# A change to a kernel

A Trainium2 kernel in raw Bass. Each change is traced through the code before it is run; then its result is given, and at the end why.

## The inputs

From the reference program:

~~~python
kernel_name = 'mk_conv_preact_d4_conv_nchw128_r2_8325ff'
~~~

The reference program's inputs, by name, type and shape:

~~~text
x: float32 [4, 64, 48, 48]
L0_conv_dw_w: float32 [64, 1, 3, 3]
L0_conv_dw_b: float32 [64]
L0_conv_ln_g: float32 [64]
L0_conv_ln_b: float32 [64]
L0_conv_w_off: float32 [64, 72]
L0_conv_b_off: float32 [72]
L0_conv_w_mask: float32 [64, 36]
L0_conv_b_mask: float32 [36]
L0_conv_w_in: float32 [64, 64]
L0_conv_b_in: float32 [64]
L0_conv_w_out: float32 [64, 64]
L0_conv_b_out: float32 [64]
L0_conv_bn_g: float32 [64]
L0_conv_bn_b: float32 [64]
L0_conv_bn_mean: float32 [64]
L0_conv_bn_var: float32 [64]
L1_conv_off_w0: float32 [18, 64, 3, 3]
L1_conv_off_b0: float32 [18]
L1_conv_dw0: float32 [64, 64, 3, 3]
L1_conv_db0: float32 [64]
L1_conv_off_w1: float32 [18, 64, 3, 3]
L1_conv_off_b1: float32 [18]
L1_conv_dw1: float32 [64, 64, 3, 3]
L1_conv_db1: float32 [64]
L1_conv_wg_w1: float32 [8, 128]
L1_conv_wg_b1: float32 [8]
L1_conv_wg_w2: float32 [2, 8]
L1_conv_wg_b2: float32 [2]
L1_conv_gp_w1: float32 [32, 64]
L1_conv_gp_b1: float32 [32]
L1_conv_gp_w2: float32 [32, 32]
L1_conv_gp_b2: float32 [32]
L1_conv_gp_w3: float32 [64, 32]
L1_conv_gp_b3: float32 [64]
L1_conv_cr_w: float32 [64, 64]
L1_conv_cr_b: float32 [64]
L2_conv_w1: float32 [32, 64]
L2_conv_b1: float32 [32]
L2_conv_a1: float32 []
L2_conv_w2: float32 [32, 64]
L2_conv_b2: float32 [32]
L2_conv_a2: float32 []
L2_conv_wa: float32 [64, 64]
L2_conv_ba: float32 [64]
L2_conv_aa: float32 []
L3_conv_W1: float32 [32, 64]
L3_conv_b1: float32 [32]
L3_conv_W2: float32 [36864, 32]
L3_conv_b2: float32 [36864]
~~~

## The kernel

This version passes the check below. Parts that the changes do not touch are left out, as marked.

~~~python
import concourse.bass as bass
from concourse import mybir
from contextlib import ExitStack, contextmanager
F32 = mybir.dt.float32
U32 = mybir.dt.uint32
ALU = mybir.AluOpType
ACT = mybir.ActivationFunctionType
AX = mybir.AxisListType
NB, C, HH, WW = 4, 64, 48, 48
PIX = HH * WW
COLS = 2 * PIX
PT = 128
TPI = PIX // PT
# ... lines 14 to 17 left out
IH, IW = 4, 6
WH, WX = IH + 6, IW + 6
# ... lines 20 to 23 left out
CH = ROWS * WW
CPI = HH // ROWS
TPC = CH // PT
# ... lines 27 to 31 left out
HID = 32
# ... lines 33 to 43 left out
        before, self.off, self.n = self.n, self.n + i * per, 0
# ... lines 45 to 55 left out
def load_stage(nc, k):
# ... lines 57 to 81 left out
    for h in range(2):
        r = slice(64 * h, 64 * h + 64)
# ... lines 84 to 92 left out
    with nc.Block() as block:
# ... lines 94 to 102 left out
        def _(pool):
# ... lines 104 to 107 left out
            pool.memset(k["ones"][:, :], 1.0).then_inc(cleared, 1)
            pool.wait_ge(cleared, 1)
    return loads
def vector_setup(nc, k):
    ctx = k["ctx"]
    steps = signal(k, "setup_steps")
    rooted = signal(k, "bn_rooted")
    with nc.Block() as block:
# ... lines 116 to 120 left out
        def _(v):
            step = Chain(v, steps)
# ... lines 123 to 129 left out
            step(v.reciprocal(bn[:, 1:2], bn[:, 0:1]))
# ... lines 131 to 134 left out
def group_norm(nc, k, tag, padded, loads=()):
    ctx = k["ctx"]
    x, xn, xp, st = k["x"], k["xn"], k["xp"], k["stats"]
    ps = k["psum"]
    sums = signal(k, tag + "_sums")
# ... lines 140 to 145 left out
    steps = signal(k, tag + "_steps")
    loaded = signal(k, tag + "_loaded")
    x3 = x[:, :].rearrange("p (b n) -> p b n", b=2)
    with nc.Block() as block:
        @block.vector
        def _(v):
            step = Chain(v, steps)
            v.tensor_reduce(st[:, 0:2], x3, AX.X, ALU.add).then_inc(sums, 1)
# ... lines 154 to 157 left out
            step(v.reciprocal(st[:, 10:12], st[:, 8:10]))
# ... lines 159 to 162 left out
        def _(pe):
            pe.wait_ge(sums, 1)
# ... lines 165 to 168 left out
        def _(act):
# ... lines 170 to 175 left out
            if padded:
                for b in range(2):
                    act.wait_ge(normed, b + 1)
                    act.activation(xp[:, b, 1:HH + 1, 1:WW + 1],
                                   xn[:, PIX * b:PIX * b + PIX].rearrange("p (y x) -> p y x", y=HH), ACT.Copy)
# ... lines 181 to 189 left out
def offsets0(nc, k, om):
    ctx, ps, xp, xn = k["ctx"], k["psum"], k["xp"], k["xn"]
# ... lines 192 to 194 left out
    S = {n: signal(k, "off0_" + n) for n in
         ("conv_ps", "conv", "mean_ps", "cent", "sq", "var_ps", "root", "z", "gelu", "om_ps", "om",
          "proj_ps", "proj", "steps", "cleared")}
# ... lines 198 to 205 left out
    with nc.Block() as block:
        @block.tensor
        def _(pe):
# ... lines 209 to 214 left out
            def chunk(b2, r, after):
# ... lines 216 to 229 left out
                for t in range(TPC):
                    mm = pe.matmul(p_om[:, t, 0:2 * OM], gel[:, PT * t:PT * t + PT], k["wom"][:, :],
# ... lines 232 to 260 left out
        def _(v):
            step = Chain(v, S["steps"])
            for b2 in range(2):
                with v.Fori(0, CPI) as r, step.body(r, 1, CPI):
# ... lines 265 to 268 left out
                    step(v.reciprocal(inv, root))
# ... lines 270 to 279 left out
def window_counts(nc, k, om):
    ctx, ps, st = k["ctx"], k["psum"], k["small"]
    S = {n: signal(k, "wide_" + n) for n in ("top", "turned", "steps", "flag")}
    with nc.Block() as block:
        @block.vector
        def _(v):
            step = Chain(v, S["steps"])
# ... lines 287 to 296 left out
def window_weights(nc, k, om, hp, hn, A, parts, rest, tmp):
    ctx = k["ctx"]
    S = {n: signal(k, "ww_" + n) for n in
         ("shifted", "exped", "steps", "hats", "ready", "prod", "used", "a", "part", "cleared")}
# ... lines 301 to 315 left out
    POOLED = (1, 4, 7)
    with nc.Block() as block:
        @block.scalar
        def _(act):
# ... lines 320 to 323 left out
            for q in range(3):
                for u in range(W):
                    act.wait_ge(S["a"], 1 + (W * (q - 1) + u + 1 if q else 0))
                    act.activation(parts[:, :, u, q, :, :], by_row((A, rest, A)[q], u), ACT.Copy)\
# ... lines 328 to 339 left out
        def _(v):
            step = Chain(v, S["steps"])
# ... lines 342 to 348 left out
            step(v.reciprocal(top, top))
# ... lines 350 to 355 left out
            own = [q for q in range(9) if q not in POOLED]
            for n in range(9):
                q = own[n - (n + 1) // 3] if n % 3 != 2 else POOLED[n // 3]
# ... lines 359 to 370 left out
                elif n % 3 == 2:
# ... lines 372 to 381 left out
def window_taps(nc, k, parts, att, pr, tail):
    ps, xq, x = k["psum"], k["xproj"], k["x"]
    BF = mybir.dt.bfloat16
    S = {n: signal(k, "wt_" + n) for n in
         ("turned", "at", "spread", "prod", "sum1", "sum2", "acc", "gated", "gate", "added")}
# ... lines 387 to 402 left out
    with nc.Block() as block:
        @block.gpsimd
        def _(pool):
            def chunk(b2, r, n, first, last):
# ... lines 407 to 414 left out
        def _(act):
            def keep(n, u):
                act.wait_ge(S["turned"], n * W + (u + 1))
                act.activation(att[0:R, CH * u:CH * u + CH], p_t[u % 2], ACT.Copy).then_inc(S["at"], 1)
            def gate(n):
                act.wait_ge(S["acc"], n * W + 2 * W)
                act.wait_ge(S["added"], n + 1)
# ... lines 422 to 424 left out
            def chunk(b2, r, n, first, last):
                for u in range(W):
# ... lines 427 to 429 left out
                    if u == 1 and not first:
# ... lines 431 to 436 left out
        def _(pe):
            def turn(n, u):
                pe.wait_ge(S["at"], n * W + (u if u else 1))
                for t in range(TPC):
                    mm = pe.transpose(p_t[u % 2][:, PT * t:PT * t + PT],
                                      flat[:, bass.ds(n * (TPC * W * R) + (t * W * R + u * R), R)], k["identb"][:, :])
                mm.then_inc(S["turned"], 1)
            def gather_sums(n, u):
# ... lines 445 to 449 left out
                pe.matmul(p_y, k["wout"][:, :], prod[u][4], start=False, stop=(u == W - 1)).then_inc(S["acc"], 1)
            def chunk(b2, r, n, first, last):
                for u in range(W):
# ... lines 453 to 461 left out
                    elif not first:
                        gather_sums(n - 1, u + 3)
            pe.sem_inc(S["added"], 1)
# ... lines 465 to 473 left out
        def _(v_):
            def finish(n):
# ... lines 476 to 479 left out
                v_.tensor_tensor(xs, xs, yb[0], ALU.add).then_inc(S["added"], 1)
            def chunk(b2, r, n, first, last):
                for u in range(W):
                    v_.wait_ge(S["acc"], n * W + (u + 1))
# ... lines 484 to 489 left out
                    if u == 2 and not first:
                        finish(n - 1)
            v_.sem_inc(S["acc"], W)
            walk(v_, chunk)
            finish(2 * CPI - 1)
def pixels_out(nc, k, tag, window, buf, loads=()):
    ps = k["psum"]
# ... lines 497 to 501 left out
    S = {n: signal(k, tag + "_" + n) for n in ("xs", "turned", "pp", "stored0", "stored1", "loaded", "xs0")}
# ... lines 503 to 507 left out
    with nc.Block() as block:
# ... lines 509 to 532 left out
        def _(act):
            for b2, r, n, par in turns(act):
                act.wait_ge(S["turned"], n + 2)
                act.wait_ge(S[f"stored{par}"], (n + (1 - par)) * 16)
                act.activation(pp[par], p_x[par], ACT.Copy).then_inc(S["pp"], 1)
# ... lines 538 to 554 left out
def quads(nc, k, tag, groups):
    ctx = k["ctx"]
    A = k["arena"]
# ... lines 558 to 571 left out
    with nc.Block() as block:
# ... lines 573 to 581 left out
        def _(act):
            for bb in range(2):
# ... lines 584 to 586 left out
                copy(act, lambda o, i: act.activation(o, i, ACT.Copy), 1).then_inc(spread, 1)
# ... lines 588 to 612 left out
def places(nc, k, tag, om, base, goff, idx, frac, ns, xfirst, tmp, mask):
    ctx = k["ctx"]
    steps = signal(k, tag + "_steps")
# ... lines 616 to 620 left out
    with nc.Block() as block:
        @block.vector
        def _(v):
            step = Chain(v, steps)
            if mask is not None:
# ... lines 626 to 633 left out
                step(v.reciprocal(top, top))
# ... lines 635 to 653 left out
            for b2 in range(2):
                for h in range(2):
# ... lines 656 to 658 left out
                    v.scalar_tensor_tensor(dst, src, float(G if mask is not None else 1), gb, ALU.mult, ALU.add)
            v.memset(idx[:, M:M + 2, :], 0)
        if mask is not None:
# ... lines 662 to 666 left out
def sample(nc, k, tag, idx, frac, mask, ns, xfirst, row, first):
    ctx, ps = k["ctx"], k["psum"]
    A = k["arena"]
    gat = [A[:, ns * row * i:ns * row * (i + 1)].rearrange("p (s n) -> p s n", s=ns) for i in range(2)]
    at = 2 * ns * row
    w4 = A[:, at:at + 2 * ns * 4].rearrange("p (h s q) -> p h s q", h=2, q=4)
    at += 8 * ns
    S = {n: signal(k, f"{tag}_{n}") for n in
         ("idx0", "idx1", "got0", "got1", "turn", "summed0", "summed1", "turned", "turned_sb",
          "taken", "prod", "act", "add", "steps", "steps_act")}
    stage = k["istage"]
    table = k["tab"].rearrange("r (i n) -> (r i) n", n=row)
    sumw = 128 if first else ns * C
    n_sum = 1 if first else 2
    acc = A[:, at:at + n_sum * sumw].rearrange("p (u n) -> p u n", u=n_sum)
    at += n_sum * sumw
    turned = A[:, at:at + (128 if first else TAPS * 128)]
    at += 128 if first else TAPS * 128
# ... lines 685 to 687 left out
    with nc.Block() as block:
# ... lines 689 to 701 left out
        def _(v):
            step = Chain(v, S["steps"])
# ... lines 704 to 707 left out
            with v.Fori(0, NT) as i, step.body(i, per, NT):
                f4 = frac[:, bass.ds(i * 2, 2), :].rearrange("p t (s a) -> p t s a", a=2)
                wy, wx = (f4[:, :, :, 1], f4[:, :, :, 0]) if xfirst else (f4[:, :, :, 0], f4[:, :, :, 1])
                m = mask[:, bass.ds(i * 2, 2), :] if first else k["ones"][:, 0:1].unsqueeze(2).to_broadcast([128, 2, ns])
# ... lines 712 to 718 left out
                for h in range(2):
# ... lines 720 to 722 left out
                    n = row // 4
# ... lines 724 to 726 left out
                    if first:
                        if h == 0:
                            v.wait_ge(S["taken"], i + 1)
                        v.tensor_reduce(
                            acc[:, 0, 64 * h:64 * h + 64].rearrange("p (g n) -> p g n", g=G),
                            gat[h].rearrange("p (g s) (q n) -> p g n (s q)", g=G, n=n), AX.X, ALU.add)\
                            .then_inc(S[f"summed{h}"], 1)
                    else:
                        v.wait_ge(S["taken"], i * 2 + h + 1)
                        v.tensor_reduce(acc[:, h, :].rearrange("p (s n) -> p s n", n=C),
                                        gat[h].rearrange("p s (q n) -> p s n q", n=n), AX.X, ALU.add)\
                            .then_inc(S[f"summed{h}"], 1)
                if first:
                    v.wait_ge(S["act"], i + 1)
                    xs = k["x"][:, bass.ds(i * PT, PT)]
                    v.tensor_tensor(yb[:, 0:128], yb[:, 0:128], yb[:, 128:256], ALU.mult).then_inc(S["prod"], 1)
                    v.wait_ge(S["prod"], i + 1)
                    v.tensor_tensor(xs, xs, yb[:, 0:128], ALU.add).then_inc(S["add"], 1)
        if first:
            @block.tensor
            def _(pe):
                pe.sem_inc(S["taken"], 1)
                with pe.Fori(0, NT) as i:
                    pe.wait_ge(S["summed0"], i + 2)
                    pe.wait_ge(S["summed1"], i + 2)
                    pe.transpose(ps[:, 0:128], acc[:, 0, :], k["ident"][:, :]).then_inc(S["taken"], 1)
# ... lines 753 to 756 left out
            def _(act):
                act.sem_inc(S["add"], 1)
                with act.Fori(0, NT) as i:
                    act.wait_ge(S["taken"], i + 2)
                    act.activation(turned, ps[:, 0:128], ACT.Copy).then_inc(S["turned_sb"], 1)
# ... lines 762 to 767 left out
        else:
            sc = k["sc"]
            @block.tensor
            def _(pe):
                pe.sem_inc(S["taken"], 2)
                with pe.Fori(0, NT) as i:
                    for h in range(2):
                        n = i * 2 + h + 1
                        pe.wait_ge(S[f"summed{h}"], i + 2)
                        for m in range(TAPS):
                            mm = pe.transpose(ps[:, 128 * m:128 * m + 128], acc[:, h, 128 * m:128 * m + 128],
# ... lines 779 to 786 left out
            def _(act):
                with act.Fori(0, NT) as i:
                    for h in range(2):
                        n = i * 2 + h + 1
                        act.wait_ge(S["taken"], n + 2)
                        act.activation(turned, ps[:, 0:TAPS * 128], ACT.Copy).then_inc(S["turned_sb"], 1)
                        act.wait_ge(S["prod"], n)
                        act.activation(sc[:, h, bass.ds(i * PT, PT)], ps[:, 2048:2176], ACT.Identity,
# ... lines 795 to 798 left out
def offsets1(nc, k, raw, o3, w):
    ps, xp = k["psum"], k["xp"]
    NP = CPI // 2
# ... lines 802 to 804 left out
    S = {n: signal(k, "off1_" + n) for n in ("conv_ps", "raw", "rep_ps", "y", "hi", "dropped", "o3", "ones")}
    p_c = [[ps[:, 512 * (2 * par + h):512 * (2 * par + h) + CH] for h in range(2)] for par in range(2)]
    p_y = [[ps[0:R3, 512 * (4 + 2 * h + c):512 * (4 + 2 * h + c) + CH] for c in range(2)] for h in range(2)]
    raws = raw.rearrange("p (h b i n) -> p h b i n", h=2, b=2, i=NP)
    pairs = [(b2, i, b2 * NP + i) for b2 in range(2) for i in range(NP)]
    four = [(h, c) for h in range(2) for c in range(2)]
    with nc.Block() as block:
        @block.gpsimd
        def _(pool):
            pool.memset(o3, 1.0).then_inc(S["ones"], 1)
            pool.wait_ge(S["ones"], 1)
            for b2, i, n in pairs:
                for e, (h, c) in enumerate(four):
                    pool.wait_ge(S["dropped"], 8 * n + 4 + e + 1)
                    r = 2 * i + c
                    cols = slice((2 * h + b2) * PIX + r * CH, (2 * h + b2) * PIX + r * CH + CH)
# ... lines 821 to 847 left out
        def _(act):
# ... lines 849 to 853 left out
            for b2, i, n in pairs:
                if n == 0:
                    keep(b2, i, n)
                for q in range(2):
                    for e, (h, c) in enumerate(four):
# ... lines 859 to 862 left out
                        act.activation(hi[h][c], y[h][c], ACT.Copy).then_inc(S["hi"], 1)
# ... lines 864 to 878 left out
def widest1(nc, k, raw):
    ps, st, n = k["psum"], k["small"], 128
    S = {n_: signal(k, "wide1_" + n_) for n_ in ("top", "turned", "steps", "flag")}
    with nc.Block() as block:
        @block.vector
        def _(v):
            step = Chain(v, S["steps"])
# ... lines 886 to 893 left out
def turn_offsets1(nc, k, raw, om, w):
    ps, d = k["psum"], k["dram"]
    NO = 2 * NO1
    NP = CPI // 2
    xs = w[:, 0:2 * CH].rearrange("p (h n) -> p h n", h=2)
    raws = raw.rearrange("p (h b m) -> p h b m", h=2, b=2)
    S = {n: signal(k, "to1_" + n) for n in ("xs", "turned", "om", "cleared", "loaded")}
    def turns(eng):
        for b2 in range(2):
            with eng.Fori(0, NP) as i:
                yield b2, i, b2 * NP + i + 1
    with nc.Block() as block:
        @block.scalar
        def _(act):
            act.sem_inc(S["turned"], 2)
            for b2, i, n in turns(act):
                act.wait_ge(S["turned"], n * 2)
                act.activation(xs, raws[:, :, b2, bass.ds(i * CH, CH)], ACT.Copy).then_inc(S["xs"], 1)
        @block.tensor
        def _(pe):
            pe.sem_inc(S["om"], 1)
            for n in range(1, 2 * NP + 1):
                pe.wait_ge(S["xs"], n)
                for c in range(2):
                    pe.wait_ge(S["om"], (n - 1) * 2 + (c + 1))
                    own = slice(64 * c, 64 * c + NO1)
                    for t in range(TPC):
                        for h in range(2):
                            mm = pe.transpose(ps[:, NO * t + NO1 * h:NO * t + NO1 * h + NO1],
                                              xs[own, h, PT * t:PT * t + PT], k["ident"][own, own])
# ... lines 924 to 944 left out
def windows1(nc, k, o3, bmat, win, sc, smp, tmp):
    ps = k["psum"]
    S = {n: signal(k, "win_" + n) for n in
         ("loaded0", "loaded1", "spread", "abs", "hat_x", "z", "b", "pe_turn", "pool_turn", "clamped_v", "sampled", "kept", "conv", "sc")}
# ... lines 949 to 965 left out
    POOLED = [(0, 3), (3, 6), (6, 9), (9, 12), (12, 14), (14, 16), (16, 17)]
    assert FIRST + PAIRS + TAPS == S1
    with nc.Block() as block:
# ... lines 969 to 982 left out
        def _(pe):
            def gen(pe, n, par, mul):
                for s in range(S1):
# ... lines 986 to 991 left out
                    if mul is not None:
                        mul(s)
            def mul(pe, n, par, part):
# ... lines 995 to 1012 left out
                elif part >= PAIRS:
# ... lines 1014 to 1030 left out
        def _(act):
            def gen(act, n, par, mul):
                for s in range(S1):
# ... lines 1034 to 1037 left out
                    if mul is not None:
                        mul(s)
            def mul(act, n, par, part):
                part -= FIRST
                if 0 <= part < PAIRS:
# ... lines 1043 to 1046 left out
                    act.activation(S4[:, :, IH * band:IH * band + IH, 2 * IW * pair:2 * IW * pair + 2 * IW],
                                   pq[part % 2].rearrange("p (s y x) -> p s y x", s=TAPS, y=IH), ACT.Copy)\
# ... lines 1049 to 1053 left out
        def _(v_):
            def gen(v_, n, par, mul):
                for s in range(S1):
# ... lines 1057 to 1066 left out
                    if s == S1 - 1:
                        v_.wait_ge(S["z"], c + 2)
                        own = bmat[par][:, CH * s:CH * s + CH]
                        v_.tensor_scalar(own, own, 0.0, None, ALU.max).then_inc(S["clamped_v"], 1)
                    if mul is not None:
# ... lines 1072 to 1093 left out
def fuse1(nc, k):
    ctx, ps = k["ctx"], k["psum"]
    sc, xn, x, st = k["sc"], k["xn"], k["x"], k["small"]
    S = {n: signal(k, "fuse_" + n) for n in
         ("v", "pe", "act", "steps", "mix_ps", "mixed", "gated", "added", "gsteps")}
# ... lines 1099 to 1111 left out
    with nc.Block() as block:
        @block.vector
        def _(v):
            step = Chain(v, S["steps"])
# ... lines 1116 to 1126 left out
            step(v.reciprocal(st[0:4, 15:16], st[0:4, 14:15]))
# ... lines 1128 to 1138 left out
            v.sem_inc(S["added"], 2)
            for b2, r, n, par in turns(v):
                v.wait_ge(S["mix_ps"], n)
                xs = x[:, bass.ds(r * CH + b2 * PIX, CH)]
                v.tensor_tensor(xs, xs, p_mix[par], ALU.add).then_inc(S["added"], 1)
                v.wait_ge(S["added"], n + 2)
# ... lines 1145 to 1173 left out
        def _(act):
# ... lines 1175 to 1188 left out
            for b2 in range(2):
                for h in range(2):
                    r = slice(64 * h, 64 * h + 64)
                    act.activation(st[r, 36 + b2:37 + b2], gate[r, 2 * h + b2:2 * h + b2 + 1], ACT.Copy)\
                        .then_inc(S["gsteps"], 1)
            act.wait_ge(S["gsteps"], 4)
            act.activation(st[:, 38:40], st[:, 36:38], ACT.Copy,
# ... lines 1196 to 1205 left out
def project2(nc, k, work, at, q4, k4, qp, kp, ones, loaded):
    ps, xn, al, neg = k["psum"], k["xn"], k["alphas"], k["neg"]
    S = {n: signal(k, "proj2_" + n) for n in
         ("e_ps", "e_split", "e_out", "v_ps", "v_biased", "v_split", "v_out", "ones", "steps")}
    buf = [work[:, CH * i:CH * i + CH] for i in range(14)]
# ... lines 1211 to 1214 left out
    four = (q4, k4)
    def chunks():
        for n in range(2 * CPI):
            yield n, n % 2, CH * n, slice(TPC * n, TPC * n + TPC)
    with nc.Block() as block:
        @block.gpsimd
        def _(pool):
            pool.memset(ones, 1.0).then_inc(S["ones"], 1)
            pool.wait_ge(S["ones"], 1)
            for h in range(2):
                pool.memset(kp[64 * h + HID:64 * h + HID + 1, :], 1.0).then_inc(S["ones"], 1)
                pool.wait_ge(S["ones"], 2 + h)
            pool.memset(k["xp_flat"], 0.0).then_inc(S["ones"], 1)
            pool.wait_ge(S["ones"], 4)
        @block.tensor
        def _(pe):
            for i in range(CPI):
                if i >= 2:
                    pe.wait_ge(S["e_split"], 2 * (i - 1))
                for e in range(2):
                    for b2 in range(2):
                        mm = pe.matmul(p_e[i % 2][e][64 * b2:64 * b2 + 64, :], k["l2w"][:, 64 * e:64 * e + 64],
                                       xn[:, PIX * b2 + CH * i:PIX * b2 + CH * i + CH], start=True, stop=True)
                    mm.then_inc(S["e_ps"], 1)
            for n, par, at_col, _ in chunks():
                if n >= 2:
                    pe.wait_ge(S["v_biased"], n - 1)
                for t in range(TPC):
                    mm = pe.matmul(p_v[par][:, PT * t:PT * t + PT], xn[:, at_col + PT * t:at_col + PT * t + PT],
                                   k["waT"][:, :], start=True, stop=True)
                mm.then_inc(S["v_ps"], 1)
        @block.scalar
        def _(act):
            act.wait_ge(S["steps"], 2)
            for i in range(CPI):
                for e in range(2):
                    act.wait_ge(S["e_ps"], 2 * i + e + 1)
                    if i >= 2:
                        act.wait_ge(S["e_out"], 2 * i + e - 3)
                    act.activation(up[i % 2][e], p_e[i % 2][e], ACT.Relu, bias=k["l2b"][:, e:e + 1])
                    act.activation(down[i % 2][e], p_e[i % 2][e], ACT.Relu, scale=-1.0, bias=neg[:, e:e + 1])\
                        .then_inc(S["e_split"], 1)
            for n, par, _, _ in chunks():
                act.wait_ge(S["v_biased"], n + 1)
                if n >= 2:
                    act.wait_ge(S["v_out"], n - 1)
                act.activation(up_v[par], ya[par], ACT.Relu)
                act.activation(down_v[par], ya[par], ACT.Relu, scale=-1.0).then_inc(S["v_split"], 1)
        @block.vector
        def _(v):
            v.tensor_scalar(neg[:, 0:2], k["l2b"][:, :], -1.0, None, ALU.mult).then_inc(S["steps"], 1)
            v.tensor_scalar(neg[:, 2:5], al[:, :], -1.0, None, ALU.mult).then_inc(S["steps"], 1)
            v.wait_ge(S["steps"], 2)
            for i in range(CPI):
                for e in range(2):
                    v.wait_ge(S["e_split"], 2 * i + e + 1)
                    v.scalar_tensor_tensor(four[e][:, CH * i:CH * i + CH], down[i % 2][e], neg[:, 2 + e:3 + e],
                                           up[i % 2][e], ALU.mult, ALU.add).then_inc(S["e_out"], 1)
            def biased(n, par):
                v.wait_ge(S["v_ps"], n + 1)
                if n >= 2:
                    v.wait_ge(S["v_split"], n - 1)
                v.tensor_tensor(ya[par].rearrange("p (t c) -> p t c", c=C), p_v[par].rearrange("p (t c) -> p t c", c=C),
                                k["ba"][:, :].unsqueeze(1).to_broadcast([128, 2 * TPC, C]), ALU.add)\
                    .then_inc(S["v_biased"], 1)
            biased(0, 0)
            for n, par, _, tiles in chunks():
                if n + 1 < 2 * CPI:
                    biased(n + 1, 1 - par)
                v.wait_ge(S["v_split"], n + 1)
                v.scalar_tensor_tensor(at[:, tiles, :].rearrange("p t c -> p (t c)"), down_v[par], neg[:, 4:5],
                                       up_v[par], ALU.mult, ALU.add).then_inc(S["v_out"], 1)
        @block.sync
        def _(sp):
            sp.wait_ge(S["e_out"], 2 * CPI)
            for u in range(NB):
                b2, h = divmod(u, 2)
                for src, dst in ((k4, kp), (q4, qp)):
                    sp.dma_start(dst[64 * h:64 * h + HID, PIX * b2:PIX * b2 + PIX], src[HID * u:HID * u + HID, :])\
                        .then_inc(loaded, 16)
# ... lines 1295 to 1314 stand in the diff
    BLOCKS = 2 * CPI
    PERIODS = BLOCKS * NP
    NM = 3 * CPI
# ... lines 1318 to 1325 stand in the diff
    def p_scores(g):
        return p_s[g % 2 if g >= 2 * LAST else 0]
    def turning(p):
        ib, kk = divmod(p, 2 * NP)
        return kk == TURN and ib + 1 < CPI
    def summing(p):
        return p >= NP and p % NP == SUM
    def maximum(p):
        return LEAD + p if LEAD + p < MAXIMA else None
    with nc.Block() as block:
        @block.sync
        def _(sp):
            for ib in range(CPI):
                sp.wait_ge(S["row"], ib + 1)
                for u in range(NB):
                    b2, h = divmod(u, 2)
                    sp.dma_start(qp[64 * h + HID:64 * h + HID + 1, PIX * b2 + CH * ib:PIX * b2 + CH * ib + CH],
                                 mrow[3 * u:3 * u + 3, :]).then_inc(S["row_set"], 16)
        @block.tensor
        def _(pe):
            def maxima(m):
                ib, r = divmod(m, NM)
                a, jc = divmod(r, CPI)
                buffers = 1 if m >= LEAD else 2
                if m >= buffers:
                    pe.wait_ge(S["reduced"], m + 1 - buffers)
                for u in range(NB):
                    own = slice(HID * u, HID * u + HID)
                    mm = pe.matmul(p_m(m)[:, u, :], q4[own, CH * ib + PT * a:CH * ib + PT * a + PT],
                                   k4[own, CH * jc:CH * jc + CH], start=True, stop=True)
                mm.then_inc(S["pairs"], 1)
            def turn(ib, issued):
                pe.wait_ge(S["maxima"], ib + 1)
# ... lines 1359 to 1369 stand in the diff
                b2, j = divmod(r, NJ)
                if r == 0:
                    pe.wait_ge(S["row_set"], 16 * NB * (ib + 1))
                buffers = 2 if g > 2 * LAST else 1
                if g >= buffers:
                    pe.wait_ge(S["probs"], g + 1 - buffers)
                if g == 2 * LAST + 1:
                    pe.wait_ge(S["reduced"], MAXIMA)
                for h in range(2):
                    own = slice(64 * h, 64 * h + HID + 1)
                    for i in range(2):
                        key = PIX * b2 + PT * j + 64 * i
                        mm = pe.matmul(p_scores(g)[64 * i:64 * i + 64, h, :], kp[own, key:key + 64],
                                       qp[own, PIX * b2 + CH * ib:PIX * b2 + CH * ib + CH], start=True, stop=True)
                mm.then_inc(S["scores"], 1)
            def values(g):
                blk, j = divmod(g, NJ)
                b2 = blk % 2
                pe.wait_ge(S["probs"], g + 1)
                if j == 0 and blk:
                    pe.wait_ge(S["both_out"], blk)
                for i in range(2):
                    for h in range(2):
                        mm = pe.matmul(p_o[64 * h:64 * h + 64, i, :],
                                       at[64 * i:64 * i + 64, b2 * TPI + j, 64 * h:64 * h + 64],
                                       pt[g % SLOTS][64 * i:64 * i + 64, CH * h:CH * h + CH],
                                       start=(j == 0), stop=(j == NJ - 1), skip_group_check=True)
                mm.then_inc(S["values"], 1)
            for m in range(NM):
                maxima(m)
            turn(0, NM)
            pe.wait_ge(S["row"], 1)
            for m in range(NM, LEAD):
                maxima(m)
            pe.wait_ge(loaded, 16 * 2 * NB)
            pe.wait_ge(S["reduced"], LEAD)
            for p in range(PERIODS):
                new = p and p % NP == 0
                issued = min(LEAD + p, MAXIMA)
                m = maximum(p)
                scores(2 * p)
                if p > LAST:
                    values(2 * p - 2)
                    if summing(p):
                        sums(p // NP - 1, issued)
                    scores(2 * p + 1)
                    values(2 * p - 1)
                    continue
                if new:
# ... lines 1419 to 1439 stand in the diff
        @block.scalar
        def _(act):
            def probs(g):
                act.wait_ge(S["scores"], g + 1)
# ... lines 1444 to 1450 stand in the diff
                act.wait_ge(S["values"], NJ * (blk + 1))
                if blk:
                    act.wait_ge(S["added"], blk)
                act.activation(both.rearrange("p (h n) -> p h n", h=2), p_o, ACT.Copy).then_inc(S["both_out"], 1)
            def keep_sums(blk):
# ... lines 1456 to 1486 stand in the diff
            def reduce(m):
                ib, r = divmod(m, NM)
                a, jc = divmod(r, CPI)
                v.wait_ge(S["pairs"], m + 1)
                if r == 0 and ib:
                    v.wait_ge(S["maxima"], ib)
                v.tensor_reduce(part.rearrange("p (a u j) -> p a u j", a=3, u=NB)[:, a, :, jc], p_m(m), AX.X, ALU.max)\
                    .then_inc(S["reduced"], 1)
                if r == NM - 1:
                    v.wait_ge(S["reduced"], m + 1)
                    if ib:
                        v.wait_ge(S["turned"], ib)
                    v.tensor_reduce(mx.rearrange("p (u a) -> p u a", u=NB),
                                    part.rearrange("p (a u j) -> p u a j", a=3, u=NB), AX.X, ALU.max, negate=True)\
                        .then_inc(S["maxima"], 1)
            def keep_row(ib):
                v.wait_ge(S["turned"], ib + 1)
# ... lines 1504 to 1525 stand in the diff
            for m in range(NM, LEAD):
                reduce(m)
            for p in range(PERIODS):
                blk, jj = divmod(p, NP)
                if turning(p):
# ... lines 1531 to 1540 stand in the diff
def dynamic3(nc, k):
    ps, x, xp, d = k["psum"], k["x"], k["xp"], k["dram"]
    A = k["arena"]
    QC = C // 4
    w2, b2t = weights3(k)
    n_w = QC * TAPS * C
    at = n_w + TAPS * C
    gen = A[:, at:at + n_w]
    at += n_w
    wb = A[:, at:at + 2 * TAPS * C].rearrange("p (b t o) -> p b t o", b=2, t=TAPS)
    at += 2 * TAPS * C
    hb = A[:, at:at + NB]
    hbd = A[:, at + NB:at + NB + 128]
    gm = k["small"][:, 4:6]
    N_G = n_w // CH
    S = {n: signal(k, "dyn_" + n) for n in
         ("steps", "pooled", "h_ps", "hbd", "gen_ps", "gen_act", "gen_v", "moved0", "moved1", "wb",
          "conv_ps", "added", "stored")}
    p_g = [ps[:, 512 * i:512 * i + CH] for i in range(4)]
    p_c = [[ps[:, 512 * (4 + 2 * par + h):512 * (4 + 2 * par + h) + CH] for h in range(2)] for par in range(2)]
    w3 = w2.rearrange("p (g n) -> p g n", n=CH)
    g3 = gen.rearrange("p (g n) -> p g n", n=CH)
    NP = CPI // 2
    pairs = [(b2, i, b2 * NP + i) for b2 in range(2) for i in range(NP)]
    four = [(h, c) for h in range(2) for c in range(2)]
    def chunk(b2, i, c):
        return slice((2 * i + c) * CH + b2 * PIX, (2 * i + c) * CH + b2 * PIX + CH)
    with nc.Block() as block:
        @block.sync
        def _(sp):
            sp.wait_ge(S["gen_act"], N_G // 2)
            sp.wait_ge(S["gen_v"], N_G // 2)
            for b2 in range(2):
                for h in range(2):
                    for q in range(4):
                        b = 2 * h + b2
                        sp.dma_start(wb[64 * h + QC * q:64 * h + QC * q + QC, b2, :, :],
                                     gen[32 * q + b:32 * q + b + 1, :]
                                     .rearrange("a (c t o) -> a c t o", c=QC, t=TAPS)).then_inc(S[f"moved{b2}"], 16)
            for b2, i, n in pairs:
                for e, (h, c) in enumerate(four):
                    sp.wait_ge(S["added"], 4 * n + e + 1)
                    sp.dma_start(d["out"].rearrange("b c y x -> b c (y x)")[2 * h + b2, :, (2 * i + c) * CH:(2 * i + c + 1) * CH],
                                 x[64 * h:64 * h + 64, chunk(b2, i, c)]).then_inc(S["stored"], 16)
            sp.wait_ge(S["stored"], 2 * 2 * CPI * 16)
        @block.tensor
        def _(pe):
            pe.wait_ge(S["pooled"], 1)
            for h in range(2):
                r = slice(64 * h, 64 * h + 64)
                mm = pe.matmul(ps[:, 512 * (6 + h):512 * (6 + h) + 2], k["w31T"][r, :], gm[r, :],
                               start=True, stop=True)
            mm.then_inc(S["h_ps"], 1)
            pe.wait_ge(S["hbd"], 4)
            for g in range(N_G):
                if g >= 4:
                    pe.wait_ge(S[("gen_act", "gen_v")[g % 2]], g // 2 - 1)
                pe.matmul(p_g[g % 4], hbd, w3[:, g, :], start=True, stop=True).then_inc(S["gen_ps"], 1)
            for b2, i, n in pairs:
                pe.wait_ge(S["wb"], b2 + 1)
                if n >= 2:
                    pe.wait_ge(S["added"], 4 * (n - 1))
                for t in range(TAPS):
                    for h, c in four:
                        mm = pe.matmul(p_c[n % 2][h][64 * c:64 * c + 64, :].rearrange("p (y x) -> p y x", y=ROWS),
                                       wb[64 * h:64 * h + 64, b2, t, :],
                                       chunk_window(xp[64 * h:64 * h + 64], b2, 2 * i + c, t),
                                       start=(t == 0), stop=(t == TAPS - 1))
                mm.then_inc(S["conv_ps"], 1)
        @block.scalar
        def _(act):
            for g in range(0, N_G, 2):
                act.wait_ge(S["gen_ps"], g + 1)
                act.activation(g3[:, g, :], p_g[g % 4], ACT.Copy).then_inc(S["gen_act"], 1)
        @block.vector
        def _(v):
            step = Chain(v, S["steps"])
            step(v.memset(hbd, 0.0))
            step(pooled_norm(v, k, gm))
            v.tensor_tensor(gm, gm, k["stats"][:, 10:12], ALU.mult).then_inc(S["pooled"], 1)
# ... lines 1621 to 1624 left out
            for q in range(4):
                r = slice(32 * q, 32 * q + 32)
# ... lines 1627 to 1634 left out
            for b2, i, n in pairs:
                v.wait_ge(S["conv_ps"], n + 1)
                for h, c in four:
                    xs = x[64 * h:64 * h + 64, chunk(b2, i, c)]
                    v.tensor_tensor(xs, xs, p_c[n % 2][h][64 * c:64 * c + 64, :], ALU.add).then_inc(S["added"], 1)
# ... lines 1640 to 1657 left out
def program(nc, dram):
    with ExitStack() as ctx:
# ... lines 1660 to 1666 left out
        for name, shape in [("vec", [128, len(V64)]), ("dw", [128, TAPS]), ("ident", [128, 128]),
# ... lines 1668 to 1675 left out
                            ("eps", [128, 1]), ("ones", [128, 1]), ("dwdiag", [128, TAPS, 128]), ("bn", [128, 6]),
# ... lines 1677 to 1689 left out
        AR = 32500
# ... lines 1691 to 1707 left out
        with nc.If(wide < WIDE):
# ... lines 1709 to 1712 left out
            A = arena[:, at:at + M * G * W * W]
# ... lines 1714 to 1800 left out
        ones = arena[:, low:low + C]
        work = arena[:, low + C:AR]
        loaded = signal(k, "halves_loaded")
        project2(nc, k, work, at, q4, k4, qp, kp, ones, loaded)
        attend2(nc, k, at, q4, k4, qp, kp, ones, loaded, work)
# ... lines 1806 to 1808 left out
        group_norm(nc, k, "gn3", True, [(w2, dram["W2"])] + [(b2t[64 * h:64 * h + 64, :], dram["b2"]) for h in range(2)])
        dynamic3(nc, k)
def yield_places(nc, k, tag, om, idx, frac, mask, ns, xfirst, low, AR):
# ... lines 1812 to 1821 left out
    A = k["arena"]
# ... lines 1823 to 1827 left out
def kernel(**inputs):
# ... lines 1829 to 1832 left out
    I = {n: np.asarray(a) for n, a in inputs.items()}
# ... lines 1834 to 1875 left out
    row = np.arange(R3) % NO1
    tap, axis = row // 2 % TAPS, row % 2
# ... lines 1878 to 1881 left out
    half, i, j = (v.ravel() for v in np.meshgrid(range(2), range(WH), range(IW), indexing="ij"))
    own = -np.stack([i, IW * half + j])[np.arange(NO1) % 2][None]
    spread = np.repeat((row[:, None] == np.arange(NO1))[:, :, None], KW, 2)
    a["sel1"] = np.concatenate([spread, own]).astype(ml_dtypes.bfloat16)
    a["rep1"] = (np.arange(128)[:, None] % 64 == row).astype(f)
    a["W2"] = L3["W2"].reshape(C, C, TAPS, HID).transpose(3, 1, 2, 0).reshape(HID, 4, -1).transpose(1, 0, 2)\
        .reshape(128, -1)
    a["b2"] = L3["b2"].reshape(C, C, TAPS).transpose(1, 2, 0).reshape(C, -1)
    pix = np.arange(PIX).reshape(TPI, PT).T
# ... lines 1891 to 1909 left out
~~~

## The check

Each version is built for the chip and then run in the instruction-level simulator with its race detector on. The run must end, and the outputs must be finite and agree with the reference within bounds. A version can fail by a data race, a semaphore race, a deadlock, NaN or inf, wrong values, a read of memory that it has not written, or a refusal by the build. The simulator fills memory that was never written with NaN and refuses most reads of bytes that still belong to an earlier tile.

## Change 1, to the kernel above

~~~diff
--- before.py
+++ after.py
@@ -1295,20 +1295,23 @@
 def attend2(nc, k, at, q4, k4, qp, kp, ones, loaded, work):
     ps, x = k["psum"], k["x"]
     W2 = 2 * CH
-    SLOTS = 6
+    SLOTS = 8
     pt = [work[:, W2 * i:W2 * i + W2] for i in range(SLOTS)]
     o = W2 * SLOTS
     acc_pool = [work[:, o + W2 * i:o + W2 * i + W2] for i in range(2)]
-    both = work[:, o + 2 * W2:o + 3 * W2]
-    o += 3 * W2
-    total, rec = work[:, o:o + CH], work[:, o + CH:o + 2 * CH]
-    o += 2 * CH
+    acc_v = [work[:, o + W2 * (2 + i):o + W2 * (3 + i)] for i in range(2)]
+    both = work[:, o + 4 * W2:o + 5 * W2]
+    total = work[:, o + 5 * W2:o + 6 * W2]
+    o += 6 * W2
+    rec = work[:, o:o + CH]
+    o += CH
     part, mx, mrow = work[:, o:o + 72], work[:, o + 72:o + 84], work[0:12, o + 84:o + 212]
     S = {n: signal(k, "att_" + n) for n in
          ("scores", "probs", "values", "pairs", "reduced", "maxima", "turned", "row", "row_set", "pool_added",
-          "sums", "sums_out", "both_out", "steps", "added")}
+          "v_added", "sums", "sums_out", "both_out", "steps", "added")}
     p_s = [ps[:, 1024 * i:1024 * i + 1024].rearrange("p (h n) -> p h n", h=2)[:, :, 0:CH] for i in range(2)]
-    p_sum, p_turn = ps[:, 2048:2048 + CH], ps[0:12, 2560:2560 + PT]
+    p_sum = ps[:, 2048:3072].rearrange("p (i n) -> p i n", i=2)[:, :, 0:CH]
+    p_turn = ps[0:12, 2560:2560 + PT]
     p_o = ps[:, 3072:4096].rearrange("p (h n) -> p h n", h=2)[:, :, 0:CH]
     NJ = TPI
     NP = NJ // 2
@@ -1318,8 +1321,11 @@
     MAXIMA = CPI * NM
     LEAD = NM + 3
     LAST = MAXIMA - LEAD
-    TURN, SUM = NP + 6, 4
-    P_ADDS = NJ - 1
+    TURN, SUM = NP + 6, 3
+    V_TILES = [[7, 8] if blk < BLOCKS - 2 else [2, 3, 6, 7, 10, 11, 14, 15] for blk in range(BLOCKS)]
+    P_TILES = [[j for j in range(NJ) if j not in own] for own in V_TILES]
+    V_BEFORE = [sum(len(own) - 1 for own in V_TILES[:blk]) for blk in range(BLOCKS + 1)]
+    P_BEFORE = [sum(len(own) for own in P_TILES[:blk]) for blk in range(BLOCKS + 1)]
     def p_m(m):
         at = 1024 if m >= LEAD else 2048 * (m % 2)
         return ps[:, at:at + 2048].rearrange("p (u n) -> p u n", u=NB)[:, :, 0:CH]
@@ -1359,11 +1365,13 @@
                 pe.wait_ge(S["reduced"], issued)
                 pe.transpose(p_turn, mx, k["ident"][:, :]).then_inc(S["turned"], 1)
             def sums(blk, issued):
-                pe.wait_ge(S["pool_added"], (blk + 1) * P_ADDS)
+                pe.wait_ge(S["pool_added"], P_BEFORE[blk + 1])
                 pe.wait_ge(S["reduced"], issued)
-                for h in range(2):
-                    mm = pe.matmul(p_sum[64 * h:64 * h + 64, :], ones, acc_pool[blk % 2][:, CH * h:CH * h + CH],
-                                   start=True, stop=True)
+                for i in range(2):
+                    own = slice(64 * i, 64 * i + 64)
+                    for h in range(2):
+                        mm = pe.matmul(p_sum[64 * h:64 * h + 64, i, :], ones[own, :],
+                                       acc_pool[blk % 2][own, CH * h:CH * h + CH], start=True, stop=True)
                 mm.then_inc(S["sums"], 1)
             def scores(g):
                 ib, r = divmod(g, 2 * NJ)
@@ -1419,21 +1427,20 @@
                     values(2 * p - 1)
                 if turning(p):
                     turn(p // (2 * NP) + 1, issued)
-                elif summing(p):
-                    sums(p // NP - 1, issued)
                 elif m is not None:
+                    if summing(p - 1):
+                        pe.wait_ge(S["sums_out"], p // NP)
                     maxima(m)
                 scores(2 * p + 1)
                 if p and not new:
                     values(2 * p - 1)
-                if (turning(p) or summing(p)) and m is not None:
-                    if summing(p):
-                        pe.wait_ge(S["sums_out"], p // NP)
-                    else:
-                        pe.wait_ge(S["row"], p // (2 * NP) + 2)
+                if turning(p) and m is not None:
+                    pe.wait_ge(S["row"], p // (2 * NP) + 2)
                     maxima(m)
                 if p < LAST:
                     values(2 * p)
+                if summing(p):
+                    sums(p // NP - 1, issued)
             values(2 * PERIODS - 2)
             values(2 * PERIODS - 1)
             sums(BLOCKS - 1, MAXIMA)
@@ -1444,7 +1451,10 @@
                 if g >= SLOTS:
                     blk, j = divmod(g - SLOTS, NJ)
                     act.wait_ge(S["values"], g - SLOTS + 1)
-                    act.wait_ge(S["pool_added"], blk * P_ADDS + max(1, j))
+                    if j in V_TILES[blk]:
+                        act.wait_ge(S["v_added"], V_BEFORE[blk] + max(1, V_TILES[blk].index(j)))
+                    else:
+                        act.wait_ge(S["pool_added"], P_BEFORE[blk] + max(1, P_TILES[blk].index(j)))
                 act.activation(pt[g % SLOTS].rearrange("p (h n) -> p h n", h=2), p_scores(g), ACT.Exp)\
                     .then_inc(S["probs"], 1)
             def keep(blk):
@@ -1456,31 +1466,34 @@
                 act.wait_ge(S["sums"], blk + 1)
                 if blk:
                     act.wait_ge(S["added"], blk)
-                act.activation(total, p_sum, ACT.Copy).then_inc(S["sums_out"], 1)
+                act.activation(total.rearrange("p (i n) -> p i n", i=2), p_sum, ACT.Copy).then_inc(S["sums_out"], 1)
             for p in range(PERIODS):
                 probs(2 * p)
                 if p and p % NP == 0:
                     keep(p // NP - 1)
+                probs(2 * p + 1)
                 if summing(p):
                     keep_sums(p // NP - 1)
-                probs(2 * p + 1)
             keep(BLOCKS - 1)
             keep_sums(BLOCKS - 1)
         @block.gpsimd
         def _(pool):
             for blk in range(BLOCKS):
-                acc = acc_pool[blk % 2]
-                for q in range(1, NJ):
-                    g = NJ * blk + q
+                acc, own = acc_pool[blk % 2], P_TILES[blk]
+                for q in range(1, len(own)):
+                    g = NJ * blk + own[q]
                     pool.wait_ge(S["probs"], g + 1)
                     if q == 1:
                         if blk >= 2:
                             pool.wait_ge(S["sums"], blk - 1)
-                        first = pt[NJ * blk % SLOTS]
+                        first = pt[(NJ * blk + own[0]) % SLOTS]
                     else:
-                        pool.wait_ge(S["pool_added"], blk * P_ADDS + q - 1)
+                        pool.wait_ge(S["pool_added"], P_BEFORE[blk] + q - 1)
                         first = acc
                     pool.tensor_tensor(acc, first, pt[g % SLOTS], ALU.add).then_inc(S["pool_added"], 1)
+                pool.wait_ge(S["v_added"], V_BEFORE[blk + 1])
+                pool.wait_ge(S["pool_added"], P_BEFORE[blk + 1] - 1)
+                pool.tensor_tensor(acc, acc, acc_v[blk % 2], ALU.add).then_inc(S["pool_added"], 1)
         @block.vector
         def _(v):
             step = Chain(v, S["steps"])
@@ -1504,22 +1517,46 @@
                 if ib:
                     v.wait_ge(S["row_set"], 16 * NB * ib)
                 v.tensor_copy(mrow, p_turn).then_inc(S["row"], 1)
-            def invert(blk):
-                v.wait_ge(S["sums_out"], blk + 1)
-                v.reciprocal(rec, total).then_inc(S["steps"], 1)
+            def add(blk, q):
+                own, acc = V_TILES[blk], acc_v[blk % 2]
+                g = NJ * blk + own[q]
+                v.wait_ge(S["probs"], g + 1)
+                if q == 1:
+                    if blk >= 2:
+                        v.wait_ge(S["pool_added"], P_BEFORE[blk - 1])
+                    first = pt[(NJ * blk + own[0]) % SLOTS]
+                else:
+                    v.wait_ge(S["v_added"], V_BEFORE[blk] + q - 1)
+                    first = acc
+                v.tensor_tensor(acc, first, pt[g % SLOTS], ALU.add).then_inc(S["v_added"], 1)
+            def invert(blk, half):
+                if half == 0:
+                    v.wait_ge(S["sums_out"], blk + 1)
+                    v.tensor_tensor(total[:, 0:CH], total[:, 0:CH], total[:, CH:W2], ALU.add).then_inc(S["steps"], 1)
+                    v.wait_ge(S["steps"], 5 * blk + 1)
+                own = slice(CH // 2 * half, CH // 2 * half + CH // 2)
+                v.reciprocal(rec[:, own], total[:, own]).then_inc(S["steps"], 1)
             def join(blk):
                 v.wait_ge(S["both_out"], blk + 1)
                 v.tensor_tensor(both[:, 0:CH], both[:, 0:CH], both[:, CH:W2], ALU.add).then_inc(S["steps"], 1)
             def divide(blk):
-                v.wait_ge(S["steps"], 3 * blk + 2)
+                v.wait_ge(S["steps"], 5 * blk + 4)
                 v.tensor_tensor(rec, rec, both[:, 0:CH], ALU.mult).then_inc(S["steps"], 1)
             def add_x(blk):
                 ib, b2 = divmod(blk, 2)
-                v.wait_ge(S["steps"], 3 * blk + 3)
+                v.wait_ge(S["steps"], 5 * blk + 5)
                 xs = x[:, PIX * b2 + CH * ib:PIX * b2 + CH * ib + CH]
                 v.tensor_tensor(xs, xs, rec, ALU.add).then_inc(S["added"], 1)
                 v.wait_ge(S["added"], blk + 1)
-            ENDING = [invert, join, divide, add_x]
+            def ending(blk, part_of):
+                if part_of < 2:
+                    invert(blk, part_of)
+                elif part_of == 2:
+                    join(blk)
+                elif part_of == 3:
+                    divide(blk)
+                else:
+                    add_x(blk)
             for m in range(NM):
                 reduce(m)
             keep_row(0)
@@ -1531,10 +1568,13 @@
                     keep_row(p // (2 * NP) + 1)
                 if maximum(p) is not None:
                     reduce(maximum(p))
-                if SUM <= jj < SUM + 4 and blk:
-                    ENDING[jj - SUM](blk - 1)
-            for part_of in ENDING:
-                part_of(BLOCKS - 1)
+                if SUM < jj <= SUM + 5 and blk:
+                    ending(blk - 1, jj - SUM - 1)
+                for q in range(1, len(V_TILES[blk])):
+                    if jj == V_TILES[blk][q] // 2 + 1:
+                        add(blk, q)
+            for part_of in range(5):
+                ending(BLOCKS - 1, part_of)
 def weights3(k):
     A, n = k["arena"], C // 4 * TAPS * C
     return A[:, 0:n], A[:, n:n + TAPS * C]
~~~

### Trace

1. Hunks in order.
- Layout: `SLOTS` goes 6 to 8; `acc_v` (two tiles) is new; `total` doubles; semaphore `v_added` is new; `p_sum` becomes `ps[:, 2048:3072]`, two halves; `p_turn` stays at 2560.
- Constants: `SUM` goes 4 to 3; `V_TILES`, `P_TILES`, `V_BEFORE`, `P_BEFORE` replace `P_ADDS`.
- `sums`: four matmuls of 64 rows each, into two halves `i`.
- PE period loop: `sums` leaves the `elif` and moves to the end of the period; the `sums_out` wait moves to the next period's `maxima`.
- ACT `probs`: the slot-reuse wait is split between Pool and Vector.
- ACT `keep_sums`: copies both halves and now follows `probs(2 * p + 1)`.
- Pool: adds only its own tiles, then adds `acc_v`.
- Vector: new `add`; `invert` in two halves; `steps` counts 5 per block.
- Vector loop: five ending parts at `SUM < jj <= SUM + 5`, then `add`.

2. Numbers. `ROWS` is left out, but `part` has 72 columns as 3 x 4 x `CPI`, so `CPI` = 6 and `CH` = 384. Then `NJ` = 18, `NP` = 9, `BLOCKS` = 12, `PERIODS` = 108, `NM` = 18, `MAXIMA` = 108, `LEAD` = 21, `LAST` = 87, `TURN` = 15. `work` now needs 11348 columns against 7892. The value of `low` is left out, so no total can be formed.

3. PSUM banks of 512 fp32. `p_s[0]` holds banks 0-1 and `p_s[1]` banks 2-3. `p_sum` now holds banks 4 and 5 (before, only 4). `p_turn` is in bank 5 and `p_o` in 6-7. For m >= 21, `p_m(m)` starts at 1024, so it covers banks 2-5. `p_sum` and `p_m` therefore share banks 4 and 5, the very columns 2048:2432 and 2560:2944. Everything depends on waits between them.

4. Is each new matmul legal? Row tile 0 (partitions 0-63) writes half 0 in bank 4; row tile 64 writes half 1 in bank 5. The Trainium skill's PSUM page forbids different row tiles in one bank at once; here each row tile has its own bank. Column tiles at 0 and 64 are separate quadrants. `ones[own, :]` and `acc_pool[...][own, ...]` start on the same partition. This closes.

5. PE order by hand, p = 12, the first summing period (12 % 9 == 3). `issued = min(LEAD + p, MAXIMA)` gives 33, and `m = maximum(12)` gives 33.
- `scores(24)`.
- `new` is false; `turning(12)` is false since 12 is not 15; `elif m is not None` is taken. `summing(11)` is false, so `maxima(33)` runs: it waits `reduced` >= 33 (`m + 1 - buffers`, buffers 1), writes banks 2-5 and raises `pairs` to 34.
- `scores(25)`, `values(23)`, `values(24)`.
- `summing(12)` is true: `sums(0, 33)`.

6. Does `sums(0, 33)` wait until `p_m(33)` has been read? Its line is `pe.wait_ge(S["reduced"], issued)` with 33. `reduced` counts one per `reduce`, so 33 covers m = 0..32 only. `reduce(33)` makes it 34. The wait repeats what `maxima(33)` already had. In the old order `sums` stood in the `elif`, ahead of this period's `maxima`, where `issued` was exact; after the move, one maximum more is outstanding than `issued` states.

7. Does some other wait order `reduce(33)` before the sums matmuls? On Vector, `reduce(33)` waits `pairs` >= 34, then `tensor_reduce` reads `p_m(33)`, banks 2-5.
- `scores(25)` and `values(24)` wait on `probs`; ACT raises it after waits on `scores`, `values`, `v_added`, `pool_added`.
- `pool_added` >= `P_BEFORE[1]` = 16 needs Vector's block-0 add, made at jj = 8 // 2 + 1 = 5, so p = 5, long before `reduce(33)` at p = 12.
- ACT at p = 12 reuses slots with tiles of block 0 and early block 1: g = 24 looks at tile 16 of block 0, g = 25 at tile 17, both Pool tiles.
- `keep(0)` at p = 9 has no `added` wait, since `if blk` is false.
None of these needs a Vector instruction as late as `reduce(33)`. The sums matmuls may write banks 4 and 5 while Vector still has to read, or is reading, the same columns.

8. The repetition. At p = 21: `maxima(42)` runs, then `sums(1, 42)` needs `reduced` >= 42, while `reduce(42)` gives 43. At p = 84, the last summing period before `LAST`: `maxima(105)`, then `sums(8, 105)`, the same gap. At p = 93 the branch `p > LAST` has no maxima, and `issued` is 108, all reduced. So the gap opens at 9 places.

9. Is the reverse side guarded? At p = 13, `summing(12)` is true and PE waits `sums_out` >= 1 before `maxima(34)`. `turn` at p = 15 follows that wait, so bank 5 is free for `p_turn`. Closed by `pe.wait_ge(S["sums_out"], p // NP)`.

10. Could anything hang first? ACT raises `sums_out` after `probs(25)`, which needs `scores(25)`, issued ahead of `sums`. `scores(26)` at p = 13 waits for `probs(25)`, with no need of `keep_sums`. Vector's `invert(0, 0)` at jj = 4, p = 13, follows. In block 10, tile 2 is reused by tile 10 (jj = 5), and its `add` is at jj = 2. No cycle is seen.

11. Vector counts. Per block: add gives 5blk + 1, the reciprocals +2 and +3, `join` +4, `divide` waits +4 and gives +5, and `add_x` waits +5. `add` for blk >= 2 waits `P_BEFORE[blk - 1]`, meaning block blk - 2 is fully pooled, so `acc_v` is free. Pool reads `acc_v` after `V_BEFORE[blk + 1]`. These agree.

12. Weighing. The fault is in step 6: the moved `sums` writes PSUM banks 4 and 5 with no wait on the reduction of the maximum just issued. The skill's PSUM page states that a TensorE write against a VectorE read in one bank and quadrant is a collision. The pair is unordered at p = 12 already. If timing lets the overwrite land first, wrong maxima could follow, but the detector looks at the unordered pair first. The forecast is a data race between PE's sums matmuls and Vector's `tensor_reduce`.

Verdict before the run: it fails with a data race (chance of passing: 4 in 100).

### Result

The version failed with a data race.

~~~text
PsumBankConflict: PSUM bank conflict (core 0): PE WRITE(ps) and the earlier DVE READ(ps) both use PSUM bank 4, partitions 0-31, and nothing orders them: the earlier instruction is DVE instruction #1596 and engine PE is only synchronized with DVE instructions through #1595.
Prior Instruction I-12306 : DVE TensorReduce wait:S[att_pairs]>=34 out=[dt.float32@arena_sb_set+29683:[[32500, 128], [6, 4]]] in=[dt.float32@ps_set+1024:[[4096, 128], [512, 4], [1, 384]]] op=AluOpType.max axis=AxisListType.X  update:S[att_reduced]++1
Current Instruction I-8381 :  PE Matmult wait:S[att_reduced]>=33 out=[dt.float32@ps_set+2048:[[4096, 64], [1, 384]]] in=[dt.float32@arena_sb_set+24640:[[32500, 64], [1, 384]], dt.float32@arena_sb_set+18432:[[32500, 64], [1, 64]]] start_tensor_calc=True stop_tensor_calc=True tile_size=(64, 64) tile_position=(0, 0) 
~~~

## Trying a fix

Step 6 found it, and 7 and 8 hold. DVE #1596 is `reduce(33)` with its `att_pairs` >= 34; the PE line, `att_reduced` >= 33 at `ps` 2048, is the first matmul of `sums(0, 33)`. The moved call must count the maximum issued in its own period.

~~~diff
--- before.py
+++ after.py
@@ -1441,5 +1441,5 @@
                     values(2 * p)
                 if summing(p):
-                    sums(p // NP - 1, issued)
+                    sums(p // NP - 1, min(issued + 1, MAXIMA))
             values(2 * PERIODS - 2)
             values(2 * PERIODS - 1)
~~~

At p = 12 the wait becomes `reduced` >= 34, which covers `reduce(33)`; at p = 84 it is 106. `reduce(33)` needs only `pairs` >= 34, raised before `sums`, so no cycle arises. The call in the `p > LAST` branch already has 108, and `turn` stands in place of its period's `maxima`, so both keep `issued`. The risk left is a second fault in the new `acc_v` or slot counts, which agree on recount. Chance of passing: 88 in 100.

The patched version passed the check.

The pass confirms that one more count orders `sums` after the reduction, and that no later fault shows in the simulator; the patched version was not run on a chip. It cures the fault and keeps the moved `sums`, giving up only its overlap with that reduction. The forecast's "`turn` stands in place of its period's `maxima`" holds for the position only: that period's `maxima(m)` follows later, after the `row` wait, so `issued` is exact for `turn`.

## Why change 1 failed

The rule comes from the PSUM page of the Trainium skill: a TensorE write and a VectorE read in one bank and quadrant need an ordering wait. In the passing kernel `elif summing(p):` put `sums` before that period's `maxima`, so `issued` counted every maximum then outstanding.

A chip is exposed too. The PSUM page says colliding accesses raise `PSUM_COLLISION` and corrupt reads, and sums landing early would replace scores that the maximum reads (not run).

The trace in hindsight. The forecast was right. Step 6 decided it, and steps 5 and 7 gave the order on PE and closed off other synchronisation. Recounted, 33, 34, bank 4 and the nine periods from `p = 12` to `p = 84` hold. One phrase of step 7 is false: at `p = 12` the tiles whose slots ACT reuses are 16 and 17, both of block 0, and none of "early block 1"; its conclusion does not depend on it. Since the patched version passes, the absence of a cycle in step 10 and the counts of step 11 stand in the simulator. Step 2 inferred `CPI` = 6 from the 72 columns of `part`, as `ROWS` is left out; the printed 384 and 6 in the message agree. Its open doubt over arena space is settled for the build.

To carry over. When a block is moved past another producer on the same queue, recount every wait threshold passed into it: here a count taken before `maxima` was one short after it, in PSUM banks that both use.
